# A change to a kernel

A Trainium2 kernel in raw Bass. Each change is traced through the code before it is run; then its result is given, and at the end why.

## The inputs

From the reference program:

~~~python
kernel_name = 'mk_adaln_d1_jaxref_r4_9f3fa3'
~~~

The reference program's inputs, by name, type and shape:

~~~text
L0_attn_x: float32 [1, 4096, 256]
L0_attn_mem: float32 [64, 256]
L0_attn_wq: float32 [256, 256]
L0_attn_wk: float32 [256, 256]
L0_attn_wv: float32 [256, 256]
L0_attn_wo: float32 [256, 256]
L0_attn_w1: float32 [1024, 256]
L0_attn_b1: float32 [1024]
L0_attn_w2: float32 [256, 1024]
L0_attn_b2: float32 [256]
L0_attn_lin1: float32 [256, 256]
L0_attn_lin2: float32 [256, 256]
L0_attn_alpha: float32 []
L0_attn_theta: float32 []
L0_ffn_wg: float32 [64, 256]
L0_ffn_shared_w1: float32 [1536, 256]
L0_ffn_shared_w2: float32 [256, 768]
L0_ffn_expert_w1: float32 [64, 1536, 256]
L0_ffn_expert_w2: float32 [64, 256, 768]
L0_c: float32 [1, 256]
L0_wmod: float32 [256, 1536]
~~~

## The kernel

This version passes the check below. Parts that the changes do not touch are left out, as marked.

~~~python
import math
from contextlib import ExitStack
import concourse.bass as bass
from concourse import mybir
F32 = mybir.dt.float32
F32R = mybir.dt.float32r
BF16 = mybir.dt.bfloat16
I32 = mybir.dt.int32
U32 = mybir.dt.uint32
ALU = mybir.AluOpType
ACT = mybir.ActivationFunctionType
AX = mybir.AxisListType.X
P = 128
# ... lines 14 to 23 left out
TPC = CH // P
# ... lines 25 to 50 left out
def flat(a):
    names = "abcd"[:len(a.shape) - 1]
    return a.rearrange(f"p {' '.join(names)} -> p ({' '.join(names)})")
# ... lines 54 to 85 left out
UNIT = 32
ROW_BYTES = -(-ROW * 4 // UNIT) * UNIT
def to_line(nc, where, name, used):
    over = used % LINE
    if over:
        where.enter_context(nc.sbuf_tensor(name, [P, (LINE - over) // 4], F32))
def shared_buffers(nc, ctx, inner):
    def sb(where, name, shape, dt=F32):
        return where.enter_context(nc.sbuf_tensor(name, shape, dt))
    return {
# ... lines 96 to 102 left out
        "w2T": [sb(inner, f"w2T_{part}", [P, HC, D], F32R) for part in ("high", "low")],
# ... lines 104 to 110 left out
    return tuple(t[at] for t in pair)
def memory_stage(nc, T, buf, psum, S):
    with ExitStack() as ctx:
        def sb(name, shape, dt=F32):
            return ctx.enter_context(nc.sbuf_tensor("a_" + name, shape, dt))
        def split(name, shape):
            return sb(name + "_high", shape, F32R), sb(name + "_low", shape, F32R)
        w1T, w2T, mod, ident, b1c, b2c = (buf[k] for k in ("w1T", "w2T", "mod", "ident", "b1c", "b2c"))
        alpha = sb("alpha", [P, 1])
        theta = sb("theta", [P, 1])
        keep = sb("keep", [P, 1])
        step = sb("step", [P, 1])
        cond = sb("cond", [P, DC])
        cond_s = sb("cond_s", [P, DC])
        fill = sb("fill", [P, 2, ROW])
        slot_id = sb("slot_id", [P, 2], I32)
# ... lines 127 to 136 stand in the diff
        with ExitStack() as at_first:
            wqk_raw = at_first.enter_context(nc.sbuf_tensor("a_wqk", [P, 2, DC, D], F32))[:]
        wqk = wqk_high, sb("wqk_low", [P, 2, DC, D], F32R)
        to_line(nc, ctx, "a_line", SHIFT)
        woT = sb("woT", [P, DC, D])
# ... lines 142 to 155 stand in the diff
        xms = [split(f"xms{q}", [P, D]) for q in range(4)]
        xT = sb("xT", [P, DC, P])
        xTs = split("xT", [P, DC, 2, P])
        qT = split("qT", [P, DC, 2, P])
        kT = split("kT", [P, DC, 3, P])
        v = sb("v", [P, 2, D])
        logit = sb("logit", [P, HEADS, P])
        prob = logit
        probT = sb("probT", [P, HEADS, 2, P])
        oT = sb("oT", [P, DC, P])
        swa = sb("swa", [P, D])
        swaT = oT
        h = flat(buf["last_row"][:])[:, 0:HID]
        e_sum = flat(buf["last_row"][:])[:, HID:HID + D]
        gp = sb("gp", [P, HID])
        hT = buf["pair"]
        e = sb("e", [P, D])
        es = [split(f"e{p}", [P, D]) for p in range(2)]
        with ExitStack() as at_first:
            cond_w = at_first.enter_context(nc.sbuf_tensor("a_cond_w", [P, DC, P], F32))[:]
        eT = split("eT", [P, DC, P])
        with ExitStack() as at_first:
            raw = [at_first.enter_context(nc.sbuf_tensor(f"a_raw{i}", [P, HID], F32))[:] for i in range(8)]
        dzs = [split(f"dz{p}", [P, HID]) for p in range(2)]
        hsp = [split(f"h{p}", [P, HID]) for p in range(2)]
        dz_raw, h_raw, w2T_raw = raw[2:4], raw[6:8], raw[4:6]
        wmod = [a.rearrange("p (k n) -> p k n", k=DC) for a in raw[0:3]]
        MOD_BANK = (7, 0, 6)
        wv_raw = h[:, 0:DC * D].rearrange("p (k n) -> p k n", k=DC)
        x_pre = [a.rearrange("p (t d) -> p t d", t=TPC)
                 for a in (dz_raw[1], h_raw[0], h_raw[1], dz_sum[:], raw[1], dz_raw[1], dz_raw[0], dz_raw[1])]
        def bank(b, n=CH):
            return psum[b][:, 0:n]
        def scores_of(b, slot):
            return psum[3 + b][:, :].rearrange("p (c t j) -> p c t j", c=DC, t=2)[:, :, slot, :]
        def pairs_done(q, pairs):
            return pairs + 1 + q % 2
        def halves(w):
            a = w[:].rearrange("p a b -> p (a b)")
            return a[:, 0:HID], a[:, HID:2 * HID]
        def mm(out, lhsT, rhs, first, last):
            return nc.tensor.matmul(out, lhsT, rhs, start=first, stop=last, skip_group_check=True)
        LAST = TILES
        def tiles(eng, body):
            for n in range(4):
                body(n, n, n // 2)
            with eng.Fori(1, TILES // 4 - 1) as i:
# ... lines 203 to 210 left out
        def known(n, least):
            return not isinstance(n, int) or n >= least
# ... lines 213 to 216 left out
        def _(sp):
# ... lines 218 to 221 left out
            sp.dma_start(wqk_raw, T["wqkT"]).then_inc(S("wqk_in"), 16)
            load_chunk(0)
            for k in range(DC):
                sp.dma_start(dW1T[:, k, :], T["w1T"][:, k, :]).then_inc(S(f"w1_in{k}"), 16)
# ... lines 226 to 228 left out
            for k in range(2):
                sp.dma_start(w2T_raw[k], T["w2T"].rearrange("p k n -> p (k n)")[:, k * HID:(k + 1) * HID])\
# ... lines 231 to 238 left out
            sp.dma_start(dW2[:], T["w2n"]).then_inc(S("w2n_in"), 16)
            for c in range(1, 4):
                load_chunk(c)
            sp.wait_ge(S("stats"), 1)
# ... lines 243 to 272 left out
            sp.wait_ge(S("stats"), 6)
# ... lines 274 to 298 left out
        def _(pool):
# ... lines 300 to 304 left out
            pool.memset(ones[:], 1.0).then_inc(S("ones"), 1)
# ... lines 306 to 330 left out
            def weight_low(i, name, raw, pair):
                pool.wait_ge(S("w_high"), i)
                pool.tensor_tensor(flat(pair[1][:]), flat(raw[:] if raw is not wqk_raw else raw),
                                   flat(pair[0][:]).bitcast(F32), ALU.subtract)\
                    .then_inc(S(name), 1)
# ... lines 336 to 341 left out
            def body(n, q, pairs):
                if known(n, 1) and not known(n, 2):
                    pool.wait_ge(S("probT_mm"), 1)
                    pool.memset(logit[:, :, 0:P - MEM], -NEG).then_inc(S("unseen"), 1)
                if q % 2 == 0 and n is not LAST:
                    wait_apart(pool, S("qk"), pairs + 1, S("passed_pool"))
                    if known(n, 1):
                        wait_apart(pool, S("s_mm"), n, S("passed_pool"))
                    for part in kT:
                        ins = pool.tensor_copy(part[:, :, 0, :], part[:, :, 2, :].bitcast(F32))
                    ins.then_inc(S("k_kept"), 1)
                pool.wait_ge(S("xm_high"), n + 1)
                wait_past(pool, S("dW_mm"), 4 * n - 8)
                pool.tensor_tensor(xms[q][1][:], xm[q % 2][:], xms[q][0][:].bitcast(F32), ALU.subtract)\
                    .then_inc(S("xm_low"), 1)
                if known(n, 2):
# ... lines 358 to 369 stand in the diff
                    wait_past(pool, S("h_low"), n)
                    pool.tensor_tensor(h[:], zb[:], sg[:], ALU.mult).then_inc(S("h"), 1)
                pool.wait_ge(S("om"), n + 1)
                pool.wait_ge(S("h"), n + 1)
                pool.tensor_tensor(om[:], h[:], om[:], ALU.mult).then_inc(S("h_om"), 1)
                pool.wait_ge(S("h_om"), n + 1)
# ... lines 376 to 381 stand in the diff
                pool.tensor_tensor(e_sum[:], e_sum[:], e[:], ALU.add).then_inc(S("e_sum"), 1)
                if known(n, 1) and not known(n, 2):
                    pool.wait_ge(S("stats"), 4)
                    pool.memset(dz_sum[:], 0.0).then_inc(S("d_zero"), 1)
            tiles(pool, body)
            sums(LAST - 1)
            sums(LAST)
        @block.scalar
        def _(act):
            act.wait_ge(S("cond_in"), 16)
            act.activation(cond_s[:], cond[:], ACT.Sigmoid).then_inc(S("cond_s"), 1)
            def weight_high(name, raw, high):
                act.wait_ge(S(name), 16)
                act.copy(high, raw).then_inc(S("w_high"), 1)
            def turned(n, p):
                act.wait_ge(S("xT_mm"), n + 1)
                if not known(n, 2):
                    wait_past(act, S("k_mm"), n)
# ... lines 400 to 403 left out
            def normalise(n, p, loads):
                act.wait_ge(S("xm"), n)
                act.wait_ge(S("xT_low"), n)
                act.wait_ge(S(f"x_in{p}"), loads * 16)
                m = n - 1
                act.activation(psum[6][:, D:2 * D], x_in[p][:], ACT.Identity, scale=rstd[:, bass.ds(m, 1)],
                               bias=offset[:, bass.ds(m, 1)]).then_inc(S("xn"), 1)
# ... lines 411 to 428 left out
            def dz_high(m, pm):
# ... lines 430 to 433 left out
                if not known(m, 1):
                    act.wait_ge(S("mod_mm"), 3)
                    act.wait_ge(S("stats"), 5)
                elif not known(m, 2):
                    act.wait_ge(S("stats"), CHUNKS)
# ... lines 439 to 442 left out
            def kept(w):
                act.activation(flat(w[:]), flat(w[:]), ACT.Copy, scale=keep[:, 0:1]).then_inc(S("kept"), 1)
            def body(n, q, pairs):
                p = q % 2
                if not known(n, 1):
                    act.wait_ge(S("k_mm"), 1)
                    act.wait_ge(S("kv_zero"), 1)
                    act.activation(qT[0][:, :, 1, :], bank(0, D).rearrange("p (c t) -> p c t", c=DC), ACT.Copy, scale=Q_SCALE)\
                       .then_inc(S("q_high"), 1)
                    act.copy(kT[0][:, :, 2, :], psum[0][:, D:2 * D].rearrange("p (c t) -> p c t", c=DC))\
                       .then_inc(S("k_high"), 1)
                elif p:
                    act.wait_ge(S("q_mm"), pairs + 1)
                    act.wait_ge(S("s_mm"), n)
                    act.activation(flat(qT[0][:]), bank(0), ACT.Copy, scale=Q_SCALE).then_inc(S("q_high"), 1)
                    act.wait_ge(S("k_mm"), pairs + 2)
                    act.wait_ge(S("k_kept"), pairs + 1)
                    act.copy(kT[0][:, :, 1:3, :], bank(3).rearrange("p (c t j) -> p c t j", c=DC, t=2))\
                       .then_inc(S("k_high"), 1)
                if not known(n, 1):
# ... lines 463 to 469 stand in the diff
                    act.copy(v[:, p, :], bank(1, D)).then_inc(S("v"), 1)
                    error_high(n - 1, 1 - p)
                act.wait_ge(S("xm"), n + 1)
                wait_past(act, S("dW_mm"), 4 * n - 8)
                act.copy(xms[q][0][:], xm[p][:]).then_inc(S("xm_high"), 1)
                if known(n, 1):
                    previous_scores(n)
                if not known(n, 1):
                    act.wait_ge(S("ones"), 1)
                act.activation(table[:], ones[:, 0:1], ACT.Exp)
                act.wait_ge(S("npeak"), n + 1)
                for s in range(HEADS):
                    ins = act.activation(prob[:, s, :], logit[:, s, :], ACT.Exp, bias=npeak[:, s:s + 1], scale=-1.0,
                                         accum_out=psums[:, s:s + 1])
                ins.then_inc(S("prob_exp"), 1)
# ... lines 485 to 487 left out
                act.wait_ge(S("zb"), 2 * n + 2)
                wait_past(act, S("gp"), n)
                act.activation(sg[:], zb[:], ACT.Sigmoid).then_inc(S("sg"), 1)
                act.activation(om[:], zb[:], ACT.Sigmoid, scale=-1.0).then_inc(S("om"), 1)
                if not known(n, 1):
                    act.wait_ge(S("offset"), 1)
                    normalise(1, 1, 1)
                elif ahead(n):
                    normalise(n + 2, p, pairs + 1 + p)
                if not known(n, 1):
                    for k in range(2):
                        weight_high(f"w2T_in{k}", w2T_raw[k], halves(w2T[0])[k])
                for g in range(2):
                    act.wait_ge(S("hT_mm"), 2 * n + g + 1)
                    wait_past(act, S("pred_mm"), n)
# ... lines 503 to 509 stand in the diff
                    dz_high(n - 1, 1 - p)
# ... lines 511 to 525 stand in the diff
                act.wait_ge(S("swa_mm"), n + 1)
                wait_past(act, S("eT_mm"), n)
                wait_past(act, S("e"), n)
# ... lines 529 to 534 stand in the diff
            tiles(act, body)
            error_high(LAST, 0)
            act.wait_ge(S("xT_first"), 16)
            act.wait_ge(S("pred_mm"), LAST + 1)
            act.copy(flat(hT[0][:]), first_xT(buf)).then_inc(S("xT_first_high"), 1)
            dz_high(LAST, 0)
            for j in range(4):
                act.wait_ge(S("dW"), 4 * (LAST - 1) + j + 1)
                k, part = j // 2, slice((j % 2) * CH, (j % 2 + 1) * CH)
                act.copy(w1T[0][:, k, part], dW1T[:, k, part]).then_inc(S("w_high"), 1)
            for g in range(4):
                act.wait_ge(S("w2T_mm"), g + 1)
                act.copy(flat(w2T[0][:, 2 * g:2 * g + 2, :]), bank(W2T_AT[g])).then_inc(S("w_high"), 1)
            act.wait_ge(S("w_high"), 15)
        @block.vector
        def _(dve):
            def weight_low(i, raw, pair):
                dve.wait_ge(S("w_high"), i)
                dve.tensor_tensor(pair[1], raw, pair[0].bitcast(F32), ALU.subtract).then_inc(S("w_low"), 1)
            def statistics(c):
                dve.wait_ge(S(f"x_pre{c}"), 16)
                wait_past(dve, S("moments"), c)
                for t in range(TPC):
                    ins = dve.bn_stats(stats[:, t, :], x_pre[c][:, t, :])
                ins.then_inc(S("stats"), 1)
                dve.wait_ge(S("stats"), c + 1)
                for t in range(TPC):
                    ins = dve.bn_aggr(moments[:, c * TPC + t, :], stats[:, t, :])
                ins.then_inc(S("moments"), 1)
# ... lines 564 to 566 left out
            dve.wait_ge(S("ones"), 1)
            for k in range(DC):
                ins = dve.tensor_scalar(cond_w[:, k, :], ones[:].to_broadcast([P, P]), cond_s[:, k:k + 1], None, ALU.mult)
            ins.then_inc(S("cond_w"), 1)
            def modulation(j):
                dve.wait_ge(S("mod_mm"), j + 1)
                dve.tensor_copy(flat(mod[:, 2 * j:2 * j + 2, :]), bank(MOD_BANK[j])).then_inc(S("mod_copied"), 1)
# ... lines 574 to 580 left out
            def modulate(n, p):
                dve.wait_ge(S("xn"), n)
                xn = psum[6][:, D:2 * D]
                dve.tensor_tensor(xn, xn, mod[:, 1, :], ALU.mult).then_inc(S("xm_scaled"), 1)
                wait_past(dve, S("xT_mm"), n - 1)
                wait_past(dve, S("xm_low"), n - 1)
                dve.wait_ge(S("xm_scaled"), n)
                dve.tensor_tensor(xm[p][:], xn, mod[:, 0, :], ALU.add).then_inc(S("xm"), 1)
            def turned_low(n, p):
                dve.wait_ge(S("xT_high"), n + 1)
                wait_past(dve, S("z_mm"), 2 * n - 2)
                dve.tensor_tensor(xTs[1][:, :, 1 - p, :], bank(6, D).rearrange("p (c t) -> p c t", c=DC),
                                  xTs[0][:, :, 1 - p, :].bitcast(F32), ALU.subtract)\
                   .then_inc(S("xT_low"), 1)
            def error_low(m, pm):
                dve.wait_ge(S("e_high"), m + 1)
                dve.tensor_tensor(es[pm][1][:], e[:], es[pm][0][:].bitcast(F32), ALU.subtract)\
# ... lines 598 to 601 left out
                dve.tensor_tensor(flat(eT[1][:]), bank(2, D), flat(eT[0][:]).bitcast(F32), ALU.subtract)\
# ... lines 603 to 612 left out
            def grad_z_low(m, pm):
                for g in range(2):
                    dve.wait_ge(S("dz_high"), 2 * m + g + 1)
                    c = slice(g * CH, (g + 1) * CH)
                    dve.tensor_tensor(dzs[pm][1][:, c], dz[:, c], dzs[pm][0][:, c].bitcast(F32), ALU.subtract)\
# ... lines 618 to 627 left out
            def part_prob(n, p):
                dve.wait_ge(S("probT_mm"), n + 1)
                wait_past(dve, S("o_mm"), n)
                turned = bank(1).rearrange("p (s i) -> p s i", s=HEADS)
                dve.tensor_tensor(probT[:, :, p, :], turned, own_T[:].unsqueeze(1).to_broadcast([P, HEADS, P]), ALU.mult)\
                   .then_inc(S("probT"), 1)
                dve.wait_ge(S("probT"), 2 * n + 1)
                dve.tensor_tensor(probT[:, :, 1 - p, :], turned, probT[:, :, p, :], ALU.subtract).then_inc(S("probT"), 1)
            def body(n, q, pairs):
                p = q % 2
                first = not known(n, 1)
                if first:
                    dve.wait_ge(S("k_high"), 1)
                    dve.scalar_tensor_tensor(out=qT[1][:, :, 1, :], in0=bank(0, D).rearrange("p (c t) -> p c t", c=DC),
                                             scalar=Q_SCALE, in1=qT[0][:, :, 1, :].bitcast(F32),
                                             op0=ALU.mult, op1=ALU.subtract)
                    dve.tensor_tensor(kT[1][:, :, 2, :], psum[0][:, D:2 * D].rearrange("p (c t) -> p c t", c=DC),
                                      kT[0][:, :, 2, :].bitcast(F32), ALU.subtract).then_inc(S("qk"), 1)
                elif p:
                    dve.wait_ge(S("q_high"), pairs + 2)
                    dve.scalar_tensor_tensor(out=flat(qT[1][:]), in0=bank(0), scalar=Q_SCALE,
                                             in1=flat(qT[0][:]).bitcast(F32), op0=ALU.mult, op1=ALU.subtract)
                    dve.wait_ge(S("k_high"), pairs + 2)
                    dve.tensor_tensor(kT[1][:, :, 1:3, :], bank(3).rearrange("p (c t j) -> p c t j", c=DC, t=2),
                                      kT[0][:, :, 1:3, :].bitcast(F32), ALU.subtract).then_inc(S("qk"), 1)
                if first:
                    for k in range(DC):
                        weight_low(1 + k, dW1T[:, k, :], (w1T[0][:, k, :], w1T[1][:, k, :]))
                    dve.wait_ge(S("masks"), 1)
                else:
                    error_low(n - 1, 1 - p)
                    if not known(n, 2):
                        modulation(2)
                seen = slice(P - MEM if first else 0, P)
                chosen = own[:, seen].unsqueeze(1).to_broadcast([P, DC, P - seen.start])
                wait_apart(dve, S("s_mm"), n + 1, S("passed_dve"))
                for b in range(2):
                    if not first:
                        wait_apart(dve, S("previous"), 2 * n - 1 + b, S("passed_dve"))
                    dve.copy_predicated(logit[:, 2 * b:2 * b + 2, seen], chosen, scores_of(b, 1)[:, :, seen]).then_inc(S("picked"), 1)
                dve.wait_ge(S("picked"), 2 * n + 2)
                dve.tensor_reduce(npeak, logit[:], AX, ALU.min).then_inc(S("npeak"), 1)
                if first:
                    weight_low(3, flat(wv_raw), (flat(wv[0][:]), flat(wv[1][:])))
                    dve.wait_ge(S("b1row_in"), 16)
                for g in range(2):
                    dve.wait_ge(S("z_mm"), 2 * n + g + 1)
                    wait_past(dve, S("h"), n)
                    wait_past(dve, S("om"), n)
                    dve.tensor_tensor(zb[:, g * CH:(g + 1) * CH], bank(5 + g), b1row[:, g * CH:(g + 1) * CH], ALU.add)\
                       .then_inc(S("zb"), 1)
                if known(n, 2) and not known(n, 3):
                    statistics(6)
                    statistics(7)
# ... lines 682 to 684 left out
                if known(n, 1) and not known(n, 2):
                    statistics(4)
                if first:
                    deviations(0, (0,), range(6, RSQRT_OPS))
                    modulation(0)
                    dve.wait_ge(S("mod_copied"), 1)
                    dve.tensor_scalar(mod[:, 1, :], mod[:, 1, :], 1.0, None, ALU.add).then_inc(S("mod_scale"), 1)
                    dve.wait_ge(S("sg"), 1)
                    dve.tensor_tensor(h[:], zb[:], sg[:], ALU.mult).then_inc(S("h"), 1)
                    dve.wait_ge(S("mod_scale"), 1)
                if known(n, 2):
                    if not known(n, 3):
                        dve.wait_ge(S("kept"), 2)
                    gather_dW(n - 2, dW1T if p else dW2, (1, 2, 3, 4))
                if first:
                    modulate(1, 1)
                elif ahead(n):
                    modulate(n + 2, p)
                if known(n, 2):
                    part_prob(n, p)
                if not first:
                    grad_z(n - 1)
# ... lines 707 to 714 stand in the diff
                                      flat(hT[0][:, 4 * g:4 * g + 4, :]).bitcast(F32), ALU.subtract)\
                       .then_inc(S("hT_low"), 1)
                if first:
                    modulation(1)
                    dve.wait_ge(S("rates_in"), 32)
                    dve.tensor_scalar(keep[:], alpha[:], -1.0, 1.0, ALU.mult, ALU.add)
                    dve.tensor_scalar(step[:], theta[:], -1.0, None, ALU.mult).then_inc(S("rates"), 1)
                dve.wait_ge(S("o_mm"), n + 1)
                wait_past(dve, S("swa_mm"), n)
                wait_past(dve, S("swaT_out"), (n - 1) * 16)
                dve.tensor_copy(flat(oT[:]), bank(5, D)).then_inc(S("oT"), 1)
                if first:
                    turned_low(1, 1)
                elif ahead(n):
                    turned_low(n + 2, p)
# ... lines 730 to 742 stand in the diff
                elif not known(n, 3):
                    deviations(1, range(1, CHUNKS))
                dve.wait_ge(S("swa"), n + 1)
                wait_past(dve, S("eT_mm"), n)
                wait_past(dve, S("e_low"), n)
                wait_past(dve, S("e_sum"), n)
                dve.scalar_tensor_tensor(out=e[:], in0=bank(7, D), scalar=step[:, 0:1], in1=b2row[:],
                                         op0=ALU.mult, op1=ALU.add).then_inc(S("pred"), 1)
                dve.wait_ge(S("pred"), n + 1)
                if first:
                    less_swa().then_inc(S("e_raw"), 1)
                    dve.wait_ge(S("e_raw"), 1)
# ... lines 755 to 765 stand in the diff
            tiles(dve, body)
            error_low(LAST, 0)
            dve.wait_ge(S("xT_first_high"), 1)
            dve.tensor_tensor(flat(hT[1][:]), first_xT(buf), flat(hT[0][:]).bitcast(F32), ALU.subtract)\
               .then_inc(S("xT_first_low"), 1)
            grad_z(LAST)
            grad_z_low(LAST, 0)
            def w1_low(j):
                k, part = j // 2, slice((j % 2) * CH, (j % 2 + 1) * CH)
                weight_low(8 + j, dW1T[:, k, part], (w1T[0][:, k, part], w1T[1][:, k, part]))
            for j in range(4):
                gather_dW(LAST - 1, dW1T, (3, 4, 5, 6), (j,))
                if j > 0:
                    w1_low(j - 1)
            w1_low(3)
            dve.wait_ge(S("small_in"), 32)
            dve.wait_ge(S("db_mm"), 1)
            for b, at in ((b1c, slice(0, HC)), (b2c, slice(HC, HC + DC))):
# ... lines 784 to 790 stand in the diff
            def modulations(js):
                pe.wait_ge(S("cond_w"), 1)
                for j in js:
                    pe.wait_ge(S(f"wmod_in{j}"), 16)
                    for k in range(DC):
                        ins = mm(bank(MOD_BANK[j]), cond_w[:, k, :], wmod[j][:, k, :], k == 0, k == DC - 1)
                    ins.then_inc(S("mod_mm"), 1)
            def turn(out, src):
                return nc.tensor.transpose(out, src, ident[:])
            def turn_x(n, p):
                pe.wait_ge(S("xm"), n + 1)
                wait_past(pe, S("zb"), 2 * n - 2 if known(n, 2) else 2 * n)
                for k in range(DC):
                    ins = turn(psum[6][:, k * P:(k + 1) * P], xm[p][:, k * P:(k + 1) * P])
                ins.then_inc(S("xT_mm"), 1)
# ... lines 806 to 814 left out
            def backward(m):
# ... lines 816 to 818 left out
                for g in range(2):
                    for k in range(DC):
                        ins = mm_split(nc, bank((7, 0)[g]), cut(eT, slice(None), k, slice(None)),
                                       cut(w2n, slice(None), k, slice(g * CH, (g + 1) * CH)), k == 0, k == DC - 1)
# ... lines 823 to 845 left out
            def gradient(n, q):
# ... lines 847 to 850 left out
                for j in part:
                    if j == 0:
                        pe.wait_ge(S("v"), n + 1)
                    elif j == 1:
# ... lines 855 to 857 left out
            def values(n, p):
                wait_past(pe, S("probT"), 2 * n)
                pe.wait_ge(S("xT_low"), n + 1)
                if not known(n, 1):
                    pe.wait_ge(S("w_low"), 3)
# ... lines 863 to 866 left out
            def hidden_layer(n, p, g, ks):
                if g == 1 and ks[0] == 0 and n is not LAST and known(n, 1):
                    pe.wait_ge(S("xT_low"), n + 2)
                for k in ks:
                    ins = mm_split(nc, bank(5 + g), cut(xTs, slice(None), k, 1 - p, slice(None)),
                                   cut(w1T, slice(None), k, slice(g * CH, (g + 1) * CH)), k == 0, k == DC - 1)
                if ks[-1] == DC - 1:
                    ins.then_inc(S("z_mm"), 1)
            def queries_and_keys(n):
                pe.wait_ge(S("xT_low"), n + 2)
                if not known(n, 2):
                    pe.wait_ge(S("wqk_low"), 1)
                wait_past(pe, S("dz"), 2 * n - 2)
                for part, at, done in ((0, 0, "q_mm"), (1, 3, "k_mm")):
                    for c in range(DC):
                        for k in range(DC):
                            ins = mm_split(nc, psum[at][:, c * D:(c + 1) * D],
                                           cut(wqk, slice(None), part, k, slice(c * P, (c + 1) * P)),
                                           [flat(a[:, k, :, :]) for a in xTs], k == 0, k == DC - 1)
                    ins.then_inc(S(done), 1)
            def turn_prob(n):
                pe.wait_ge(S("prob"), n + 1)
                if known(n, 2):
                    pe.wait_ge(S("dW"), 4 * n - 7)
                else:
                    pe.wait_ge(S("v"), n + 1)
                for head in range(HEADS):
                    ins = turn(psum[1][:, head * P:(head + 1) * P], prob[:, head, :])
                ins.then_inc(S("probT_mm"), 1)
            def body(n, q, pairs):
                first = not known(n, 1)
                p = q % 2
                if first:
                    pe.wait_ge(S("wqk_in"), 16)
                    pe.wait_ge(S("xT"), 1)
                    for j in range(4):
                        for k in range(DC):
# ... lines 904 to 917 stand in the diff
                    for i, (left, right) in enumerate(((0, 0), (0, 1), (1, 0))):
                        for b in range(2):
                            rows = slice(b * DH, (b + 1) * DH)
                            ins = mm(psum[3 + b][:, c * D:(c + 1) * D], qT[left][rows, c, 1 - p, :], kT[right][rows, c, 1 - p:3 - p, :],
                                     i == 0, i == 2)
                ins.then_inc(S("s_mm"), 1)
                if first:
                    for k in range(DC):
                        pe.wait_ge(S("w_low"), k + 1)
                        hidden_layer(n, p, 0, (k,))
                if known(n, 1) and not known(n, 2):
                    pe.wait_ge(S("mod_copied"), 3)
                hidden_layer(n, p, 1, (0, 1))
                if first:
                    values(n, p)
                    modulations((0,))
                if known(n, 2):
                    gradient(n, q)
                    turn_prob(n)
                if not first:
                    backward(n - 1)
                if not known(n, 2):
                    turn_prob(n)
                pe.wait_ge(S("h"), n + 1)
                for g in range(2):
                    if known(n, 2):
                        pe.wait_ge(S("dW"), 4 * n - 5 + g)
                    for b in range(4):
                        ins = turn(psum[3 + g][:, b * P:(b + 1) * P], h[:, (4 * g + b) * P:(4 * g + b + 1) * P])
                    ins.then_inc(S("hT_mm"), 1)
                if first:
                    turn_x(1, 1)
                elif ahead(n):
                    turn_x(n + 2, p)
                if first:
                    modulations((1,))
                pe.wait_ge(S("probT"), 2 * n + 2)
                pe.wait_ge(S("v"), n + 1)
                for c in range(DC):
                    for t in range(2):
                        for b in range(2):
                            hd = 2 * c + b
                            ins = mm(psum[5][b * DH:(b + 1) * DH, c * P:(c + 1) * P],
                                     v[:, t, hd * DH:(hd + 1) * DH], probT[:, HEAD_AT[hd], t, :], t == 0, t == 1)
                ins.then_inc(S("o_mm"), 1)
                wait_past(pe, S("dz"), 2 * n - 1)
                if first:
                    pe.wait_ge(S("mod_copied"), 1)
                for k in range(HC):
# ... lines 967 to 973 stand in the diff
                if first:
                    pe.wait_ge(S("wo_in"), 16)
                pe.wait_ge(S("oT"), n + 1)
                for k in range(DC):
                    ins = mm(psum[7][:, D:2 * D], oT[:, k, :], woT[:, k, :], k == 0, k == DC - 1)
                ins.then_inc(S("swa_mm"), 1)
                if first:
                    turn_x(2, 0)
            turn_x(0, 0)
            tiles(pe, body)
            def last_w1(at, t, first, last):
                for j in range(4):
                    ins = mm_split(nc, bank(3 + j),
                                   cut(xms[at], slice(None), slice((j // 2) * P, (j // 2 + 1) * P)),
                                   cut(dzs[t], slice(None), slice((j % 2) * CH, (j % 2 + 1) * CH)), first, last)
# ... lines 989 to 993 left out
            def turn_w2(groups):
                for g in groups:
                    for b in range(4):
                        j, k = 2 * g + b // 2, b % 2
                        nc.tensor.matmul(psum[W2T_AT[g]][:, b * P:(b + 1) * P], dW2[:, k, j * P:(j + 1) * P], ident[:],
# ... lines 999 to 1025 left out
            for j in range(HC):
                mm(psum[3][:, j:j + 1], dz_sum[:, j * P:(j + 1) * P], ones[:, 0:1], True, True)
            for j in range(DC):
                ins = mm(psum[3][:, HC + j:HC + j + 1], e_sum[:, j * P:(j + 1) * P], ones[:, 0:1], True, True)
            ins.then_inc(S("db_mm"), 1)
def token_stage(nc, ctx, T, buf, psum, S):
    def sb(name, shape, dt=F32):
        return ctx.enter_context(nc.sbuf_tensor("b_" + name, shape, dt))
    def split(name, shape):
        return sb(name + "_high", shape, F32R), sb(name + "_low", shape, F32R)
    w1T, w2T, mod, ident, b1c, b2c = (buf[k] for k in ("w1T", "w2T", "mod", "ident", "b1c", "b2c"))
# ... lines 1037 to 1044 left out
    before = sb("before", [P, P], BF16)
# ... lines 1046 to 1069 left out
    stats = sb("stats", [P, TPC, 6])
# ... lines 1071 to 1082 left out
    def bank(b, n=CH):
# ... lines 1084 to 1241 left out
        def body(c, after, more, p=None):
# ... lines 1243 to 1298 left out
    def vector(dve):
# ... lines 1300 to 1314 left out
        def low(out, raw, high):
            return dve.tensor_tensor(out, raw, high.bitcast(F32), ALU.subtract)
# ... lines 1317 to 1325 left out
        def scores(c, at):
# ... lines 1327 to 1330 left out
            dve.tensor_tensor(lg[:], lp, wide(lmax[:], E), ALU.subtract).then_inc(S("lg"), 1)
# ... lines 1332 to 1360 left out
        def slots_of(c, index, p=None):
# ... lines 1362 to 1371 left out
            dve.tensor_tensor(slot[:], slot_base[:].unsqueeze(1).to_broadcast([P, TPC, E]), rank[:], ALU.subtract)\
# ... lines 1373 to 1416 left out
        def residual(c, x2, hm, last):
# ... lines 1418 to 1428 left out
            for t in range(TPC):
                ins = dve.bn_stats(stats[:, t, :], x2[:, t, :])
            ins.then_inc(S("stats"), 1)
            wait_apart(dve, S("stats"), c + 1, S("passed_dve"))
            for t in range(TPC):
                ins = dve.bn_aggr(moments[:, t, :], stats[:, t, :])
# ... lines 1435 to 1440 left out
            for t in range(TPC):
                ins = dve.tensor_scalar(hm[:, t, :], x2[:, t, :], moments[:, t, 0:1], rstd[:, t:t + 1],
                                        ALU.subtract, ALU.mult)
# ... lines 1444 to 1448 left out
        def body(c, after, more, p=None):
# ... lines 1450 to 1481 left out
        for g in range(4):
            low(flat(w2T[1][:, 2 * g:2 * g + 2, :]), bank(W2T_AT[g]), flat(w2T[0][:, 2 * g:2 * g + 2, :]))\
# ... lines 1484 to 1506 left out
    def tensor(pe):
# ... lines 1508 to 1587 left out
        def hidden_layer(c, after, js):
            if after:
                pe.wait_ge(S("xT_low"), c)
            for j in js:
                if not after and j >= 4:
                    pe.wait_ge(S("w2T_low"), j - 3)
                if j in (2, 3):
                    wait_past(pe, S("x2_raw"), 2 * c - 3 + j)
                if j == 6 and after:
                    wait_past(pe, S("base_raw"), 2 * c - 2)
                for k in range(DC):
                    ins = mm_split(nc, bank((BANK_Z if after else BANK_FIRST)[j]), cut(w1T, slice(None), k, slice(j * P, (j + 1) * P)),
                                   [block_of(a, k) for a in xTs], k == 0, k == DC - 1)
                ins.then_inc(S("z_mm"), 1)
        def body(c, after, last=False, begun=0):
            hidden_layer(c, after, range(begun, HC))
# ... lines 1604 to 1615 left out
            for m in range(DC):
                for k in range(HC):
                    if m == 0 and k % 2 == 0:
                        pe.wait_ge(S("h2_low"), c * 4 + k // 2 + 1)
                    ins = mm_split(nc, bank(3 + m), cut(w2T, slice(None), k, slice(m * P, (m + 1) * P)),
# ... lines 1621 to 1636 left out
            if not after:
                hidden_layer(1, True, range(AHEAD))
# ... lines 1639 to 1673 left out
def expert_stage(nc, ctx, T, buf, held, psum, S, B):
    def sb(name, shape, dt=F32):
        return ctx.enter_context(nc.sbuf_tensor("c_" + name, shape, dt))
# ... lines 1677 to 1731 left out
    def sync(sp):
# ... lines 1733 to 1735 left out
        def step(n, q, i):
# ... lines 1737 to 1742 left out
            elif q % QUAD == 0:
# ... lines 1744 to 1794 left out
    def vector(dve):
        def low(out, raw, high):
            return dve.tensor_tensor(out, raw, high.bitcast(F32), ALU.subtract)
# ... lines 1798 to 1879 left out
    def tensor(pe):
        def turn_x(n, q, i):
# ... lines 1882 to 1893 left out
            elif j == 0:
# ... lines 1895 to 1984 left out
def kernel(**inputs):
# ... lines 1986 to 1996 left out
    arrays = {
# ... lines 1998 to 2003 left out
        "w2T": split(w["attn_w2"].T),
        "w2n": split(w["attn_w2"]),
# ... lines 2006 to 2030 left out
~~~

## The check

Each version is built for the chip and then run in the instruction-level simulator with its race detector on. The run must end, and the outputs must be finite and agree with the reference within bounds. A version can fail by a data race, a semaphore race, a deadlock, NaN or inf, wrong values, a read of memory that it has not written, or a refusal by the build. The simulator fills memory that was never written with NaN and refuses most reads of bytes that still belong to an earlier tile. The race detector takes semaphore waits and drains, with what follows from them, as order. Queue order serves between TensorE's matmuls and transposes, except in the row-tile case below; on another engine it does not order a compute instruction's write after an earlier compute instruction's read, whatever the distance. It also counts as data races, when nothing orders them, two engines on one PSUM bank and 32-partition quadrant, reads included; two matmuls from different row tiles of one tiling mode into one bank and quadrant; and two Pool instructions in which different Q7 cores both read or both write the same 16 partitions, the cores being counted from each operand's start partition. A wait on an engine's compute instruction covers its earlier compute instructions. Most reads of SBUF or PSUM bytes last written under another tensor's name are refused, padding included.

## Change 1, to the kernel above

~~~diff
--- before.py
+++ after.py
@@ -127,10 +127,12 @@
         half = sb("half", [P, TILES])
         offset = sb("offset", [P, TILES])
         table = sb("table", [P, 1])
+        ones = sb("ones", [P, 1])
+        stats = sb("stats", [P, TPC, 6])
         small = buf["small"]
         rstd = small[:, 0:TILES]
         npeak, psums, prec = (small[:, TILES + a * HEADS:TILES + (a + 1) * HEADS] for a in range(3))
-        odd = 4 * UNIT + 2 * UNIT + 81 * UNIT + UNIT + 2 * P + UNIT
+        odd = 4 * UNIT + 2 * UNIT + 81 * UNIT + UNIT + 2 * P + UNIT + UNIT + 3 * UNIT
         to_line(nc, ctx, "a_shift", odd - SHIFT)
         wv = split("wv", [P, DC, D])
         wqk_high = sb("wqk_high", [P, 2, DC, D], F32R)
@@ -142,14 +144,12 @@
         w2n = split("w2n", [P, DC, HID])
         b1row = sb("b1row", [P, HID])
         b2row = sb("b2row", [P, D])
-        ones = sb("ones", [P, 1])
         own = sb("own", [P, P], I32)
         own_T = sb("own_T", [P, P])
         dW1T = sb("dW1T", [P, DC, HID])
         dW2 = sb("dW2", [P, DC, HID])
         dz_sum = sb("dz_sum", [P, HID])
         om, dz, zb, sg = (buf["early"][:, p * HID:(p + 1) * HID] for p in range(4))
-        stats = sb("stats", [P, TPC, 6])
         moments = sb("moments", [P, TILES, 2])
         x_in = [sb(f"x_in{p}", [P, D]) for p in range(2)]
         xm = [sb(f"xm{p}", [P, D]) for p in range(2)]
@@ -358,12 +358,13 @@
                     if not known(n, 3):
                         pool.wait_ge(S("d_zero"), 1)
                     sums(n - 2)
-                if not known(n, 1):
-                    pool.wait_ge(S("k_mm"), 1)
-                    weight_low(4, "wqk_low", wqk_raw, wqk)
                 pool.wait_ge(S("prec"), n + 1)
                 pool.tensor_tensor(prob[:], prob[:], prec.unsqueeze(2).to_broadcast([P, HEADS, P]),
                                    ALU.mult).then_inc(S("prob"), 1)
+                if not known(n, 1):
+                    pool.wait_ge(S("w_high"), 5)
+                    pool.tensor_tensor(halves(w2T[1])[1], w2T_raw[1], halves(w2T[0])[1].bitcast(F32), ALU.subtract)\
+                        .then_inc(S("w2_last_low"), 1)
                 pool.wait_ge(S("sg"), n + 1)
                 if known(n, 1):
                     wait_past(pool, S("hT_mm"), 2 * n)
@@ -376,6 +377,8 @@
                 wait_past(pool, S("dz"), 2 * n)
                 pool.tensor_tensor(gp[:], om[:], sg[:], ALU.add).then_inc(S("gp"), 1)
                 if not known(n, 1):
+                    pool.wait_ge(S("k_mm"), 1)
+                    weight_low(6, "wqk_low", wqk_raw, wqk)
                     weight_low(7, "w2n_low", dW2, w2n)
                 pool.wait_ge(S("e"), n + 1)
                 wait_past(pool, S("e_sum"), n)
@@ -463,7 +466,6 @@
                     for k in range(DC):
                         weight_high(f"w1_in{k}", dW1T[:, k, :], w1T[0][:, k, :])
                     weight_high("wv_in", flat(wv_raw), flat(wv[0][:]))
-                    weight_high("wqk_in", flat(wqk_raw), flat(wqk[0][:]))
                 if known(n, 1):
                     act.wait_ge(S("v_mm"), n + 1)
                     wait_past(act, S("o_mm"), n)
@@ -503,7 +505,8 @@
                     act.copy(flat(hT[0][:, 4 * g:4 * g + 4, :]), bank(3 + g)).then_inc(S("hT_high"), 1)
                 if not known(n, 1):
                     turned(1, 1)
-                    normalise(2, 0, 1)
+                    weight_high("wqk_in", flat(wqk_raw), flat(wqk[0][:]))
+                    weight_high("w2n_in", flat(dW2[:]), flat(w2n[0][:]))
                 elif ahead(n):
                     turned(n + 2, p)
                 if known(n, 1):
@@ -511,15 +514,13 @@
                 act.wait_ge(S("h"), n + 1)
                 wait_past(act, S("dW_mm"), 4 * n - 4 - 4 * p)
                 if not known(n, 1):
-                    act.wait_ge(S("w_low"), 5)
+                    act.wait_ge(S("w_low"), 4)
+                    act.wait_ge(S("w2_last_low"), 1)
                 elif not known(n, 2):
                     act.wait_ge(S("stats"), 3)
                 act.copy(hsp[p][0][:], h[:]).then_inc(S("h_high"), 1)
                 if not known(n, 1):
-                    weight_high("w2n_in", flat(dW2[:]), flat(w2n[0][:]))
-                    act.wait_ge(S("rates"), 1)
-                    act.wait_ge(S("w_low"), 2)
-                    kept(dW1T)
+                    normalise(2, 0, 1)
                 elif not known(n, 2):
                     act.wait_ge(S("w2n_low"), 1)
                     kept(dW2)
@@ -529,6 +530,9 @@
                 act.copy(swa[:], psum[7][:, D:2 * D]).then_inc(S("swa"), 1)
                 if not known(n, 1):
                     turned(2, 0)
+                    act.wait_ge(S("rates"), 1)
+                    act.wait_ge(S("w_low"), 2)
+                    kept(dW1T)
                 if known(n, 2) and not known(n, 3):
                     act.wait_ge(S("offset"), 2)
             turned(0, 0)
@@ -707,8 +711,8 @@
                 if not known(n, 2):
                     part_prob(n, p)
                 for g in range(2):
-                    if first:
-                        weight_low(5 + g, w2T_raw[g], (halves(w2T[0])[g], halves(w2T[1])[g]))
+                    if first and g == 0:
+                        weight_low(4, w2T_raw[0], (halves(w2T[0])[0], halves(w2T[1])[0]))
                     dve.wait_ge(S("hT_high"), 2 * n + g + 1)
                     wait_past(dve, S("pred_mm"), n)
                     dve.tensor_tensor(flat(hT[1][:, 4 * g:4 * g + 4, :]), bank(3 + g),
@@ -730,13 +734,10 @@
                 if not first:
                     grad_z_low(n - 1, 1 - p)
                 if first:
-                    statistics(1)
-                    modulate(2, 0)
-                    for c in (2, 3):
-                        statistics(c)
                     dve.wait_ge(S("b2row_in"), 16)
                     dve.wait_ge(S("rates"), 1)
                     dve.tensor_scalar(b2row[:], b2row[:], step[:, 0:1], None, ALU.mult).then_inc(S("b2row"), 1)
+                    modulate(2, 0)
                     dve.wait_ge(S("b2row"), 1)
                 elif not known(n, 2):
                     statistics(5)
@@ -755,11 +756,14 @@
                     dve.memset(e[0:P - MEM, :], 0.0).then_inc(S("e"), 1)
                 else:
                     less_swa().then_inc(S("e"), 1)
+                if first:
+                    turned_low(2, 0)
                 dve.wait_ge(S("h_high"), n + 1)
                 dve.tensor_tensor(hsp[p][1][:], h[:], hsp[p][0][:].bitcast(F32), ALU.subtract)\
                    .then_inc(S("h_low"), 1)
                 if first:
-                    turned_low(2, 0)
+                    for c in (1, 2, 3):
+                        statistics(c)
             turned_low(0, 0)
             statistics(0)
             deviations(0, (0,), range(6))
@@ -784,7 +788,7 @@
                 dve.scalar_tensor_tensor(out=b[:], in0=b[:], scalar=keep[:, 0:1], in1=psum[3][:, at],
                                          op0=ALU.mult, op1=ALU.add).then_inc(S("b_new"), 1)
             dve.wait_ge(S("b_new"), 2)
-            dve.wait_ge(S("w_low"), 9)
+            dve.wait_ge(S("w_low"), 8)
         @block.tensor
         def _(pe):
             pe.wait_ge(S("ident"), 1)
@@ -904,14 +908,17 @@
                             ins = mm(psum[0][:, j * P:(j + 1) * P], wqk_raw[:, j // 2, k, (j % 2) * P:(j % 2 + 1) * P],
                                      xT[:, k, :], k == 0, k == DC - 1)
                     ins.then_inc(S("k_mm"), 1)
-                elif p:
+                elif p and known(n, 2):
                     queries_and_keys(n)
                 if not first:
                     values(n, p)
                 if known(n, 1) and not known(n, 2):
+                    hidden_layer(n, p, 0, (0, 1))
                     modulations((2,))
+                    queries_and_keys(n)
+                elif not first:
+                    hidden_layer(n, p, 0, (0, 1))
                 if not first:
-                    hidden_layer(n, p, 0, (0, 1))
                     turn_error(n - 1)
                 pe.wait_ge(S("qk"), pairs_done(q, pairs))
                 for c in range(DC):
@@ -967,7 +974,7 @@
                     if k % 4 == 0:
                         pe.wait_ge(S("hT_low"), 2 * n + k // 4 + 1)
                         if first:
-                            pe.wait_ge(S("w_low"), 4 + k // 4)
+                            pe.wait_ge(S("w_low"), 4) if k == 0 else pe.wait_ge(S("w2_last_low"), 1)
                     ins = mm_split(nc, bank(7, D), cut(hT, slice(None), k, slice(None)),
                                    cut(w2T, slice(None), k, slice(None)), k == 0, k == HC - 1)
                 ins.then_inc(S("pred_mm"), 1)
~~~

### Trace

1. The hunks, in order.
 - Layout: `ones` and `stats` move ahead of `small`. `odd` grows by UNIT + 3*UNIT.
 - Pool, n=0: the `wqk_low` subtraction moves after `gp` and waits `w_high` 6. A new Pool subtraction writes `halves(w2T[1])[1]` and increments `w2_last_low`.
 - Scalar, n=0: the `wqk_in` copy leaves the start. It and the `w2n_in` copy go after `turned(1, 1)`. `h_high` waits `w_low` 4 and `w2_last_low` 1. `normalise(2, 0, 1)` (bank 6) goes after `h_high`, and `kept(dW1T)` after `turned(2, 0)`.
 - Vector, n=0: one w2T `weight_low` remains (index 4). `modulate(2, 0)` follows b2row, `turned_low(2, 0)` goes before `h_low`, and `statistics(1..3)` go last. The closing wait is `w_low` 8.
 - TensorE, n=1: `hidden_layer(n, p, 0, (0, 1))` and `modulations((2,))` now precede `queries_and_keys(n)`.
 - TensorE, n=0 pred: waits `w_low` 4 at k=0 and `w2_last_low` 1 at k=4.

2. Layout. `stats` is [P,4,6] F32 = 96 bytes = 3 units of 32, and `ones` is one unit, so the addition to `odd` matches the two moved tensors. Total size hardly moves.

3. Do the `w_high` indices match the new Scalar order? The order is w1 (1, 2), wv (3), w2T halves (4, 5), wqk (6), w2n (7). Readers: Vector `weight_low(4, w2T_raw[0]...)`, Pool `w_high` 5 for half 1, Pool 6 for wqk, Pool 7 for w2n. Each matches. At the end, 7 + 4 + 4 = 15 meets `act.wait_ge(S("w_high"), 15)`, and `weight_low(8 + j)` still names the w1T pieces.

4. `w_low` counts: w1 (1, 2), wv (3), w2T half 0 (4), then four from `w1_low`, giving 8. The closing wait of 8 fits. In pred, k=0 needs groups 0 to 3 (half 0, `w_low` 4), and k=4 needs half 1 (`w2_last_low` 1).

5. Raw buffers. `w2T_raw` is `raw[4:6]`, lying over `hsp[0]` high and low. Scalar overwrites the first with `h_high` after `w_low` 4 and `w2_last_low` 1. Vector overwrites the second after `dve.wait_ge(S("h_high"), n + 1)`, which carries the Pool read with it. Ordered. The new Pool operands are all SBUF, legal for that engine.

6. `wqk_low` occupies the bytes of `wqk_raw`. Pool writes it after `k_mm` 1 (TensorE reads done) and `w_high` 6 (Scalar's read done). Its consumer waits `pe.wait_ge(S("wqk_low"), 1)` at n=1. Pool reaches it after `gp`, whose inputs come from n=0 work only, and TensorE at n=1 is not among them. No cycle there.

7. Does the h_high / normalise(2) move form a cycle? Scalar: `turned(1, 1)` needs `xT_mm` 2; `h_high` needs h 1, `w_low` 4 and `w2_last_low` 1; `normalise(2)` needs xm 2 and `xT_low` 2. Vector gives `xT_low` 2 in `turned_low(1, 1)`, before `modulate(2, 0)`. Vector then waits xn 2, Scalar supplies it, TensorE's `turn_x(2, 0)` waits xm 3, and Scalar's `turned(2, 0)` comes after swa, which needs `swa_mm`. TensorE issues `swa_mm` before `turn_x(2, 0)`. The chain resolves. The `w2n_in` load behind the earlier copy follows partly unprinted sync lines, so its gating cannot be read fully.

8. Late statistics: `x_pre[1]` and `x_pre[2]` are `raw[6]`, `raw[7]`, over `hsp[1]`. Scalar's n=1 `h_high` waits stats 3, which covers both. `x_pre[3]` is `dz_sum`; Pool clears it after stats 4. `statistics(1..3)` wait on `x_pre` loads and on `moments`, and `deviations(1, ...)` is only at n=2. These close.

9. TensorE at n=1. `MOD_BANK = (7, 0, 6)`, so `modulations((2,))` writes all of bank 6. What last used bank 6? `turn_x(2, 0)`, the last act of n=0, wrote xT of tile 2 into `psum[6]` columns 0 to 255 and incremented `xT_mm` to 3. Its readers are Scalar `turned(2, 0)` and Vector `turned_low(2, 0)`, which reads `bank(6, D)` and raises `xT_low` to 3.

10. Which wait put the modulation after those readers before the change? With n=1, p=1, `queries_and_keys(n)` ran first and began with `pe.wait_ge(S("xT_low"), n + 2)`, that is 3. The changed branch is `elif p and known(n, 2)`, false at n=1, and the call now stands after `modulations((2,))`.

11. Is there a replacement? TensorE's waits between `turn_x(2, 0)` and the modulation are:
 - `values(1, 1)`: `wait_past(pe, S("probT"), 2)`, satisfied by n=0 `part_prob`, which precedes `oT`; and `xT_low` 2, from `turned_low(1, 1)`. Its remaining four lines are left out; its output bank, bank 1, is read by `bank(1, D)` in Scalar.
 - `hidden_layer(1, 1, 0, (0, 1))`: g is 0, so the `xT_low` n + 2 wait inside `if g == 1` is skipped.
 - `modulations`: `cond_w` 1, set before the tiles, and `wmod_in2` 16, a load into raw[2] that precedes any reuse of it. Its issuing line is unprinted, but nothing in raw[2] calls for a wait on xT of tile 2.
 None covers `xT_low` 3 or `xT_high` 3.

12. Could an earlier wait imply it? `turn_x(2, 0)` waited xm 3, which precedes its own transposes, so it cannot cover reads of their result. The wait for 3 arrives only in the following `queries_and_keys(1)`, after the bank was overwritten. The Scalar and Vector reads of bank 6 and the TensorE write share bank and quadrants with nothing ordering them. The Trainium skill's PSUM page says a TensorE write beside another engine's access to one bank and quadrant is a collision that hardware does not arbitrate.

13. Remaining places. Bank 5 under the moved `hidden_layer`: TensorE had waited oT 1, so Vector's read of bank 5 is done. Banks 0 and 3 in `queries_and_keys`: TensorE passed `hT_low` 2, after the bank 3 and 4 reads. Bank 0 held modulation 1; Vector copied it before oT, covered by the same oT wait. After the modulation, `pe.wait_ge(S("mod_copied"), 3)` still guards the g=1 layer.

14. Weighing: counts, layout and raw buffer reuse hold. The order of bank 6 at n=1 does not: the overwrite has no order with `turned(2, 0)` and `turned_low(2, 0)` on any schedule. If it came early, tile 2's xT would also be wrong, but the race detector should report the unordered accesses first. A data race on PSUM bank 6 is the forecast.

Verdict before the run: it fails with a data race (chance of passing: 5 in 100).

### Result

The version failed with a data race.

~~~text
PsumBankConflict: PSUM bank conflict (core 0): Activation READ(bank6) and the earlier PE WRITE(bank6) both use PSUM bank 6, partitions 0-31, and nothing orders them: the earlier instruction is PE instruction #108 and engine Activation is only synchronized with PE instructions through #94.
Prior Instruction I-3083 :  PE Matmult out=[dt.float32@bank6_set:[[512, 128], [1, 512]]] in=[dt.float32@a_raw2_set+512:[[1024, 128], [1, 512]], dt.float32@a_cond_w_set+128:[[256, 128], [1, 128]]] start_tensor_calc=False stop_tensor_calc=True tile_size=(128, 128) tile_position=(0, 0)  update:S[a_mod_mm]++1
Current Instruction I-662 : ACT TensorCopy wait:S[a_xT_out]>=16 out=[dt.float32@a_xT_set:[[256, 128], [1, 256]]] in=[dt.float32@bank6_set:[[512, 128], [1, 256]]]  update:S[a_xT]++1
~~~

## Trying a fix

Steps 10 to 12 found it: PE #108 is `modulations((2,))` writing bank 6, and the Activation copy into `a_xT`, likely in `turned(2, 0)`, is ordered only through PE #94. The repair can restore `xT_low` 3 before that write; the moved matmuls can stay where they are.

~~~diff
--- before.py
+++ after.py
@@ -915,4 +915,5 @@
                 if known(n, 1) and not known(n, 2):
                     hidden_layer(n, p, 0, (0, 1))
+                    pe.wait_ge(S("xT_low"), n + 2)
                     modulations((2,))
                     queries_and_keys(n)
~~~

Vector raises `xT_low` to 3 after `xT_high` 3, so the wait puts both engines' bank 6 reads before the modulation, as the passing kernel's order did. `turned_low(2, 0)` needs only work of tile 0's pass, so no cycle is seen. `values` and the g=0 layer still run before the wait; their banks 1 and 5 are covered by `probT` and `oT`. The left-out load order and a second hidden race remain the risk. Chance of passing: 85 in 100.

The patched version passed the check.

The pass confirms that `xT_low` 3 before `modulations((2,))` suffices in the simulator; the patched version was not run on a chip. It cures the fault. Issuing the modulation after `queries_and_keys(n)` would also order it, but would take back part of the change. That the wait covers Scalar's copy, and that `values` writes bank 1, rested on left-out lines.

## Why change 1 failed

The rule is that of bank and quadrant: a TensorE write must be ordered with the other engines' reads and writes there. It is stated in the check and on the Trainium skill's PSUM page. Before the change, the first line of `queries_and_keys(1)` gave that order.

A chip is at risk too (not run): the code leaves the accesses unordered, so tile 2's xT can be lost. The page says a TensorE write against a ScalarE read on one bank and quadrant at the same time raises `PSUM_COLLISION`.

The trace in hindsight. The forecast was right, by the real cause. Steps 9 to 12 decided it, and they hold. The message settles the doubt about an implied order for Scalar's copy (it does not name Vector's read), and the pass of the patched version, which adds only the wait that step 10 found displaced, bears out the cause. Steps 7 and 11 leaned on unprinted sync lines for the `w2n_in` and `wmod_in2` loads, and step 11 also on the unprinted end of `values`; the pass shows no fault in the check from any of these. The trace named no second fault, and none showed once the wait was in place.

To carry over. When a matmul group is moved ahead of another call on TensorE, list the waits inside the call it used to follow, and check each PSUM bank it writes for reads and writes by Scalar and Vector that only those waits covered.
